# A change to a kernel

A Trainium2 kernel in Tile. Each change is traced through the code before it is run; then its result is given, and at the end why.

## The inputs

From the reference program:

~~~python
kernel_name = 'mk_xattn_ffn_d4_seqx_r8_cc85b9'
~~~

The reference program's inputs, by name, type and shape:

~~~text
x: float32 [32, 64, 128]
ctx_1024: float32 [32, 64, 128]
mask_Bx1xSxS2_ik0: int32 [32, 1, 64, 64]
L0_ffn_w1: float32 [512, 128]
L0_ffn_conv_w: float32 [512, 1, 3]
L0_ffn_conv_b: float32 [512]
L0_ffn_w2: float32 [128, 512]
L1_xattn_Wk: float32 [128, 128]
L1_xattn_Wq: float32 [128, 128]
L1_xattn_Wv: float32 [128, 128]
L1_xattn_Wu: float32 [128, 128]
L1_xattn_bu: float32 [128]
L1_ffn_Wg: float32 [128, 8]
L1_ffn_bg: float32 [8]
L1_ffn_W1: float32 [8, 128, 512]
L1_ffn_b1: float32 [8, 512]
L1_ffn_W2: float32 [8, 512, 128]
L1_ffn_b2: float32 [8, 128]
L2_xattn_Wq: float32 [16, 128, 8]
L2_xattn_Wk: float32 [16, 128, 8]
L2_xattn_Wv: float32 [16, 128, 8]
L2_xattn_Wo: float32 [128, 128]
L2_xattn_bo: float32 [128]
L2_ffn_phi: float32 [128, 64, 32]
L2_ffn_W: float32 [64, 128, 128]
L2_ffn_b: float32 [64, 128]
L3_xattn_Wq: float32 [128, 128]
L3_xattn_bq: float32 [128]
L3_xattn_Wk: float32 [128, 128]
L3_xattn_bk: float32 [128]
L3_xattn_Wv: float32 [128, 128]
L3_xattn_bv: float32 [128]
L3_xattn_Wo: float32 [128, 128]
L3_xattn_bo: float32 [128]
L3_ffn_proj_w: float32 [6, 128]
L3_ffn_anchors: float32 [6, 6]
L3_ffn_routing_temp: float32 []
L3_ffn_w1: float32 [6, 128, 64]
L3_ffn_w2: float32 [6, 64, 128]
~~~

## The kernel

This version passes the check below. Parts that the changes do not touch are left out, as marked.

~~~python
from contextlib import ExitStack
import concourse.bass as bass
import concourse.tile as tile
from concourse import mybir
from concourse._compat import with_exitstack
F32 = mybir.dt.float32
BF16 = mybir.dt.bfloat16
I32 = mybir.dt.int32
U32 = mybir.dt.uint32
AF = mybir.ActivationFunctionType
ALU = mybir.AluOpType
AX = mybir.AxisListType
P = 128
B, S, D = 32, 64, 128
NT = B * S // P
NG = 4
TG = NT // NG
# ... lines 18 to 22 left out
Z_LT, Z_I, Z_J, Z_K, Z_T, Z_P, Z_END = 0, 128, 256, 280, 288, 304, 305
R_BU, R_BO2, R_BO3, R_BG, R_AN, R_RT, R_END = 0, 128, 256, 384, 392, 428, 429
def _bc(ap, axis, n):
    u = ap.unsqueeze(axis)
    shape = list(u.shape)
    shape[axis] = n
    return u.to_broadcast(shape)
@with_exitstack
def tile_layers(ctx: ExitStack, tc: tile.TileContext, io, out):
    nc = tc.nc
    keep = ctx.enter_context(tc.tile_pool(name="keep", bufs=1, reuse_waits="tile"))
    small = ctx.enter_context(tc.tile_pool(name="small", bufs=4, reuse_waits="tile"))
    work = ctx.enter_context(tc.tile_pool(name="work", bufs=2, reuse_waits="tile"))
    dram = ctx.enter_context(tc.tile_pool(name="dram", bufs=1, space=bass.MemoryType.DRAM))
    ps_stack = ctx.enter_context(ExitStack())
    pools = [
        ps_stack.enter_context(tc.tile_pool(name=n, bufs=k, space=bass.MemoryType.PSUM, reuse_waits="tile"))
        for n, k in (("psb", 2), ("psm", 4))
    ]
    def bank(name):
        if len(pools) == 1:
            return banks2(name)[:, :512]
        return pools[1].tile([P, 512], F32, tag="m", name=name)
# ... lines 46 to 67 left out
    rows = keep.tile([P, R_END], F32, name="rows")
    vec = keep.tile([P, V_END], F32, name="vec")
    wat = keep.tile([P, 12, D], F32, name="wat")
    pe_at = [None]
    ident = con[:, C_ID : C_ID + P]
    ones = keep.tile([P, P], F32, name="ones")
# ... lines 74 to 115 left out
    def transposed(tiles, name):
        ps = bank(f"{name}_T")
        for t, a in enumerate(tiles):
            nc.tensor.transpose(ps[:, t * P : (t + 1) * P], a, ident)
        return ps
# ... lines 121 to 123 left out
        ps = transposed([xl[:, t, :] for t in range(TG)], f"{name}{g}")
# ... lines 125 to 127 left out
    def add_to(g, ps):
        nc.vector.tensor_tensor(
            X[g].rearrange("p t d -> p (t d)"), X[g].rearrange("p t d -> p (t d)"), ps, ALU.add
        )
# ... lines 132 to 141 left out
    f0 = f0_stack.enter_context(tc.tile_pool(name="f0p", bufs=1, side="right", reuse_waits="tile"))
# ... lines 143 to 149 left out
    half1 = {}
# ... lines 151 to 158 left out
    def l1_keys(g, cq, pool):
        ps = banks2(f"kv{g}")
# ... lines 161 to 171 left out
        ps = transposed(
            [ks[:, 2 * a : 2 * a + 2].rearrange("p h q u -> p (h q u)") for a in range(4)], f"kv{g}"
        )
        psv = ps.rearrange("p (a k b) -> p a k b", a=4, b=8)
        for h in range(2):
            half = slice(h * 64, h * 64 + 64)
# ... lines 178 to 180 left out
    def l1_scores(p, qs):
        sc = banks2(f"s1_{p}")
        for t2 in range(2):
            for h in range(2):
                for b2 in range(2):
                    half = slice(h * 64, h * 64 + 64)
                    b = 4 * (p % 2) + 2 * t2 + b2
                    pe_at[0] = nc.tensor.matmul(
                        sc[b2 * 64 : b2 * 64 + 64, h * 512 + t2 * 256 : h * 512 + t2 * 256 + 256],
                        qs[half, b, :],
                        kb1[p // 2][half, b].rearrange("p h m -> p (h m)"),
                        start=True,
                        stop=True,
                    )
        return sc.rearrange("p (n m) -> p n m", m=S)
    def l1_less(sc, pool, tag, name):
        mx = small.tile([P, 16], F32, tag="sm_x", name=f"{name}_x")
        nc.vector.tensor_reduce(mx, sc, AX.X, ALU.max)
        e = pool.tile([P, 16, S], F32, tag=tag, name=name)
        nc.vector.tensor_tensor(e, sc, _bc(mx, 2, S), ALU.subtract)
        return e
    def l1_turn(eT, e, h, name):
        ef = e.rearrange("p n m -> p (n m)")
        ps = transposed([ef[:, (4 * h + k) * P : (4 * h + k + 1) * P] for k in range(4)], name)
        nc.scalar.copy(eT[:, h].rearrange("p t a r -> p (t a r)"), ps)
# ... lines 206 to 216 left out
    def second_steps(pool):
        vt, sc_, e_, eT_, po_, o_ = {}, {}, {}, {}, {}, {}
        def load(g):
            vt[g] = pool.tile([P, 8, S], F32, tag="l1_vt", name=f"vt{g}", bufs=3)
            l1_load(vt[g], v_dram[g])
        def scores(p):
            sc_[p] = l1_scores(p, vt[p // 2])
        def largest(p):
            e_[p] = l1_less(sc_.pop(p), pool, "l1_ve", f"ve{p}")
        def expo(p):
            nc.scalar.activation(e_[p], e_[p], AF.Exp, scale=0.25)
        def turn(p):
            eT_[p] = pool.tile([P, 2, 2, 2, P], F32, tag="l1_veT", name=f"veT{p}", bufs=1)
            for h in range(2):
                l1_turn(eT_[p], e_[p], h, f"vt{p}_{h}")
        def values(p):
            ps = bank(f"vo{p}")
            for t2 in range(2):
                l1_values(ps, 2 * p + t2, eT_[p])
            po_[p] = pool.tile([P, 272], F32, tag="l1_vp", name=f"vo{p}")
            nc.scalar.copy(po_[p], ps[:, :272])
        def divide(p):
            g = p // 2
            if p % 2 == 0:
                o_[g] = pool.tile([P, TG, D], F32, tag="l1_vo", name=f"vo{g}", bufs=1)
            po = po_.pop(p).rearrange("p (n k) -> p n k", k=17)
# ... lines 243 to 245 left out
            nc.vector.tensor_tensor(o, po[:, :, :16], _bc(rz, 2, 16), ALU.mult)
        def project(g):
            ps = transposed([o_[g][:, t, :] for t in range(TG)], f"vp{g}")
            oT = work.tile([P, 512], F32, tag="oT", name=f"vp{g}_oT")
# ... lines 250 to 258 stand in the diff
        return lambda *todo: [f(p) for n, *ps in todo for f in steps if f.__name__ == n for p in ps]
    kd = {(ly, g): dram.tile([P, 512], F32, name=f"kd{ly}_{g}") for ly in (2, 3) for g in range(NG)}
    vd = {(ly, g): dram.tile([P, 8 * 8 * 18], F32, name=f"vd{ly}_{g}") for ly in (2, 3) for g in range(NG)}
    def keys16(ly, g, pool, vb):
        at = 1 + 4 * (ly - 1)
        cT = ctxT[:, g * 512 : (g + 1) * 512]
        ps = bank(f"a{ly}k{g}")
        nc.tensor.matmul(ps, wat[:, at, :], cT, start=True, stop=True)
        ks = pool.tile([P, 512], F32, tag=("l1_ks", "l1_vs")[g % 2], name=f"a{ly}kT{g}", bufs=1)
        if ly == 2:
            nc.scalar.copy(ks, ps)
        else:
            nc.scalar.activation(ks, ps, AF.Identity, bias=vec[:, V_BK : V_BK + 1])
        nc.scalar.dma_start(kd[ly, g], ks)
        for q in range(2):
            ps = bank(f"a{ly}v{g}_{q}")
            for b in range(4):
                c = (4 * q + b) * S
                for h in range(2):
                    nc.tensor.matmul(
                        ps[h * 64 : h * 64 + 64, b * D : (b + 1) * D],
                        cT[:, c : c + S],
                        wat[:, at + 1, :],
                        start=True,
                        stop=True,
                    )
            psv = ps.rearrange("p (b a h k) -> p b a h k", b=4, a=8, h=2)
            for h in range(2):
                half = slice(h * 64, h * 64 + 64)
                nc.scalar.copy(vb[half, 4 * q : 4 * q + 4, :, h, :8], psv[half, :, :, h, :])
        nc.scalar.dma_start(vd[ly, g], vb.rearrange("p b a h k -> p (b a h k)"))
# ... lines 290 to 293 left out
    cb3 = f0.tile([3, 512], BF16, name="cb3")
    w2q = f0.tile([P, 512], BF16, name="w2q")
    def mean_abs(name, pool):
# ... lines 297 to 299 left out
        nc.vector.tensor_reduce(s, w, AX.X, ALU.add, apply_absolute_value=True)
        ps = bank(f"{name}_p")
        nc.tensor.matmul(ps[:, :1], ones, s, start=True, stop=True)
        return w, ps
    def quantised(name, w, ps, q):
# ... lines 305 to 308 left out
        step = f0.tile([P, 1], F32, name=f"{name}_st")
        nc.vector.reciprocal(step, sc)
        nc.vector.tensor_scalar(w, w, sc, ROUND, ALU.mult, ALU.add)
        nc.vector.tensor_scalar(w, w, -ROUND, 1.0, ALU.add, ALU.min)
        nc.vector.tensor_scalar(q if q is not None else w, w, -1.0, None, ALU.max)
        return w, step
    def load_conv0():
        nc.sync.dma_start(
            w1k.rearrange("p k f -> p (k f)"), io["conv"][:, : 3 * 512].to_broadcast([P, 3 * 512])
        )
        return lambda w1: nc.gpsimd.tensor_tensor(w1k, w1k, _bc(w1, 1, 3), ALU.mult)
# ... lines 320 to 332 stand in the diff
        rc = small.tile([P, TG], F32, tag="q_r", name=f"{name}_r")
        nc.vector.reciprocal(rc, m)
        s = small.tile([P, TG], F32, tag="q_s", name=f"{name}_s")
        nc.vector.tensor_scalar(s, rc, 127.0, None, ALU.mult)
# ... lines 337 to 353 left out
    def tokens0(g):
        xq, s1, st1 = token_scales(g)
        for t in range(TG):
            nc.scalar.activation(
                xq[:, t, :], xq[:, t, :], AF.Identity, bias=round_c, scale=s1[:, t : t + 1]
            )
            nc.vector.tensor_scalar(
# ... lines 361 to 368 stand in the diff
        nc.scalar.copy(xp[:, 1], psv)
        nc.scalar.copy(xp[:, 2, :, : S - 1], psv[:, :, 1:])
        return xp
    with tc.tile_pool(name="dtw", bufs=1, reuse_waits="tile") as dp:
        db_stack = ExitStack()
        db = db_stack.enter_context(tc.tile_pool(name="dtwb", bufs=2, reuse_waits="tile"))
        vb16 = dp.tile([P, 8, 8, 2, 9], F32, name="vb16")
        at = dp.tile([B, S + 1], F32, name="at")
        nc.gpsimd.memset(at[:, S:], float(S - 1))
        nc.gpsimd.memset(at[:, 0:1], 0.0)
# ... lines 379 to 384 stand in the diff
        rw = dp.tile([P, 16, S], F32, name="rw")
        nc.sync.dma_start(rw.rearrange("p i j -> p (i j)"), io["rw"].to_broadcast([P, 16 * S]))
        nc.sync.dma_start(wat, io["wat"].rearrange("p (w e) -> p w e", e=D))
        nc.sync.dma_start(rows, io["rows"].to_broadcast([P, R_END]))
        nc.sync.dma_start(vec, io["vec"])
        cqs = []
        for k, tag in enumerate(("tb", "tc")):
            cq = dp.tile([P, 2, 4, P], F32, tag=tag, name=f"cq{k}")
# ... lines 393 to 398 left out
        for v in (vb1.rearrange("p b a h k -> p (b a h k)"), vb16.rearrange("p b a h k -> p (b a h k)")):
            n = v.shape[1] // P
            nc.scalar.activation(
                v.rearrange("p (n q) -> p n q", q=P), _bc(ones, 1, n), AF.Copy, scale=0.0
            )
        for h in range(2):
            half = slice(h * 64, h * 64 + 64)
            for v, b, a, k, x in ((vb1, B, 4, 16, 2.0), (vb16, 8, 8, 8, 1.0)):
                nc.scalar.activation(
                    v[half, :, :, h, k:],
                    ones[half, : b * a].rearrange("p (b a k) -> p b a k", a=a, k=1),
                    AF.Copy,
                    scale=x,
                )
# ... lines 413 to 419 stand in the diff
            psv = d2ps[h].rearrange("p (t j) -> p t j", j=S)
            csq = db.tile([P, 512], F32, tag="csq", name=f"csq{g}", bufs=2)
            cT = ctxT[:, g * 512 : (g + 1) * 512]
# ... lines 423 to 425 left out
            xm = db.tile([P, 512], F32, tag="xm", name=f"xm{g}")
            nc.scalar.activation(xm, pt, AF.Copy, scale=-2.0)
            xsq = db.tile([P, 512], F32, tag="xsq", name=f"xsq{g}", bufs=1)
            nc.scalar.activation(xsq, pt, AF.Square)
            for r in range(2):
                nc.tensor.matmul(
                    psv[r * 64 : r * 64 + 64, q * TG : (q + 1) * TG, :],
                    ones[:, :64],
# ... lines 434 to 437 left out
            for b in range(8):
# ... lines 439 to 444 left out
                nc.tensor.matmul(
                    dst, csq[:, b * S : (b + 1) * S], ones[:, :S], start=False, stop=b >= 6
                )
        start = len(nc.cur_bb.bb.instructions)
        for h in range(2):
            ps = d2ps[h]
            d2 = db.tile([P, 512], F32, tag="d2", name=f"d2s{h}", bufs=1)
            nc.vector.tensor_scalar(d2, ps, 0.0, None, ALU.max)
            sq = db.tile([P, 512], F32, tag="sq", name=f"sq{h}")
            nc.scalar.activation(sq, d2, AF.Sqrt)
            gi = db.tile([P, 512], I32, tag="gi", name=f"gi{h}", bufs=1)
            nc.vector.tensor_scalar(gi, d2.bitcast(I32), 1, None, ALU.logical_shift_right)
            nc.vector.tensor_scalar(gi, gi, -1.0, float(0x5F3759DF), ALU.mult, ALU.add)
            er = db.tile([P, 512], F32, tag="er", name=f"er{h}", bufs=1)
            nc.scalar.activation(er, sq, AF.Square)
# ... lines 460 to 467 stand in the diff
                    sq[r * 64 : r * 64 + 64, :].rearrange("p (t j) -> p t j", j=S),
                )
            if h == 0:
                w1, w1_sum = mean_abs("w1T", db)
                w2, w2_sum = mean_abs("w2T", db)
        start_sp = len(nc.cur_bb.bb.instructions)
        for q in range(4):
# ... lines 475 to 482 stand in the diff
        second = second_steps(db)
        for g in range(NG):
            l1_keys(g, cqs[g], dp)
        second(("load", 0))
        l1_padded(0, nc.sync)
        second(("load", 1))
        l1_padded(1, nc.sync)
        for g in range(2, NG):
            nc.gpsimd.memset(kb1[g], 0.0)
            l1_padded(g, nc.gpsimd)
        second(("scores", 0, 1), ("load", 2))
        keys16(2, 0, dp, vb16)
        keys16(2, 1, dp, vb16)
        part = dp.tile([P, 17, S + 1], F32, name="part")
        for i in range(S):
            up = small.tile([B, S], F32, tag="dtw_m", name=f"up{i}")
            nc.vector.tensor_tensor(up, cost[:, i, 1:], cost[:, i, :S], ALU.min)
            nc.vector.tensor_tensor_scan(
                cost[:, i + 1, 1:], up, dist[:, i, :], BIG, ALU.min, ALU.add
            )
            if i == 44:
                second(
                    ("largest", 0, 1), ("scores", 2, 3), ("expo", 0, 1), ("turn", 0), ("values", 0), ("turn", 1),
# ... lines 506 to 511 stand in the diff
        cxp = dp.tile([P, (S + 1) * (S + 1)], F32, tag="cost", name="cxp")
        cx = cxp[:, : NT * D].rearrange("p (t d) -> p t d", d=D)
        pblk = cxp[:, NT * D : 2 * NT * D].rearrange("p (t d) -> p t d", d=D)
        nc.sync.dma_start(
            cx.rearrange("p (g t) d -> p g t d", t=TG),
# ... lines 517 to 526 stand in the diff
        nc.vector.tensor_tensor(stp, cd, cu, ALU.min)
        nc.vector.tensor_tensor(stp, stp, cl, ALU.is_le)
        go = dp.tile([P, 16, S], F32, tag="tb", name="go")
        nc.vector.tensor_tensor(go, cd, cu, ALU.is_le)
        nc.vector.scalar_tensor_tensor(go, go, -0.75, rw, ALU.mult, ALU.add)
# ... lines 532 to 534 left out
        nc.vector.tensor_tensor_scan(stf, gof, gof, 0.0, ALU.max, ALU.max)
        nc.vector.memset(go[:, :, 0:1], 0.0)
        nc.vector.tensor_tensor(go[:, :, 1:], stp[:, :, 1:], stp[:, :, : S - 1], ALU.subtract)
        gob = dp.tile([B, S, S], F32, tag="bij", name="gob")
# ... lines 539 to 549 stand in the diff
            nc.vector.scalar_tensor_tensor(
# ... lines 551 to 562 stand in the diff
                nc.tensor.matmul(
                    ps[r * 64 : r * 64 + 64, k * NT : (k + 1) * NT],
                    at[:, k : k + S],
                    ident[:B, r:B:2],
                    start=True,
                    stop=True,
                )
        lohi = dp.tile([P, 2, NT], F32, name="lohi")
        nc.vector.tensor_copy(lohi, ps[:, : 2 * NT].rearrange("p (k t) -> p k t", k=2))
# ... lines 572 to 600 stand in the diff
        for engine in (mybir.EngineType.PE, mybir.EngineType.Pool, mybir.EngineType.SP):
            in_order(start_sp, engine)
        db_stack.close()
    aw = l1_stack.enter_context(tc.tile_pool(name="a1w", bufs=2, side="right", reuse_waits="tile"))
# ... lines 605 to 609 left out
    def project_steps(g, o, w, name, bias=None):
        oT = work.tile([P, 512], F32, tag="oT", name=f"{name}_oT")
        def turn():
            ps = transposed([o[:, t, :] for t in range(TG)], name)
            if bias is None:
                nc.scalar.copy(oT, ps)
            else:
                nc.scalar.activation(oT, ps, AF.Identity, bias=bias)
        def project():
            ps = bank(f"{name}_o")
            for t in range(TG):
                nc.tensor.matmul(
                    ps[:, t * D : (t + 1) * D], oT[:, t * P : (t + 1) * P], w, start=True, stop=True
                )
            add_to(g, ps)
        return [turn, project]
    def add_row(g, at):
        nc.gpsimd.tensor_tensor(X[g], X[g], _bc(rows[:, at : at + D], 1, TG), ALU.add)
    def l1_query_steps(g):
        v = {}
        def normalise():
            v["xl"] = norm(g, "n2", scalar=True)
            nc.vector.tensor_tensor(X[g], X[g], half1.pop(g), ALU.add)
        def turn_over():
            ps = transposed([v["xl"][:, t, :] for t in range(TG)], f"x1_{g}")
            v["xq"] = aw.tile([P, 4, 16, 8], F32, tag="xq", name=f"xq{g}", bufs=1)
            nc.scalar.copy(v["xq"], ps.rearrange("p (b q k) -> p q k b", q=4, k=16))
        def queries():
            ps = bank(f"q1_{g}")
            for q in range(4):
                nc.tensor.matmul(
                    ps[:, q * P : (q + 1) * P],
                    v["xq"][:, q].rearrange("p k b -> p (k b)"),
                    wat[:, 0, :],
# ... lines 644 to 646 left out
            qs = aw.tile([P, 8, 16, 4], F32, tag="qs", name=f"qs{g}", bufs=1)
            nc.scalar.copy(qs, ps.rearrange("p (q h u) -> p h u q", q=4, h=8))
            nc.sync.dma_start(q_dram[g].rearrange("h p r -> p h r"), qs.rearrange("p h u q -> p h (u q)"))
            qv_[g] = aw.tile([P, 8, S], F32, tag="qv", name=f"qv{g}")
            l1_load(qv_[g], q_dram[g])
        return [normalise, turn_over, queries]
    J0 = 14
# ... lines 654 to 659 stand in the diff
                eT_[p] = aw.tile([P, 2, 2, 2, P], F32, tag="eT1", name=f"t1_{p}_eT")
            l1_turn(eT_[p], e_[p], h, f"t1_{p}_{h}")
        p, odd = divmod(j, 2)
        if odd and 0 <= p < NT // 2:
            nc.scalar.activation(e_[p], e_[p], AF.Exp, scale=0.25)
        if odd and 0 <= p - 2 < NT // 2:
            ps = bank(f"v1_{p - 2}_v")
            for t2 in range(2):
                l1_values(ps, 2 * (p - 2) + t2, eT_[p - 2])
# ... lines 669 to 676 stand in the diff
            outs[g] = aw.tile([P, TG, D], F32, tag="o1", name=f"o1_{g}")
        psv = ps[:, :272].rearrange("p (n k) -> p n k", k=17)
        rz = small.tile([P, 16], F32, tag="sm_r", name=f"d1_{p}_r")
        nc.vector.reciprocal(rz, psv[:, :, 16])
        nc.vector.tensor_tensor(
            outs[g][:, 2 * (p % 2) : 2 * (p % 2) + 2, :].rearrange("p t (h k) -> p (t h) k", k=16),
            psv[:, :, :16],
            _bc(rz, 2, 16),
            ALU.mult,
        )
    for g in range(NG):
        for at, step in zip((9, 11, 12), l1_query_steps(g)):
            later.setdefault(4 * g + at - J0, []).append(step)
        out_steps = {}
        later.setdefault(4 * g + 8, []).insert(
            0, lambda g=g, d=out_steps: d.setdefault(g, project_steps(g, outs[g], wat[:, 3, :], f"u1_{g}"))[0]()
        )
        later.setdefault(4 * g + 9, []).insert(0, lambda g=g, d=out_steps: d.pop(g)[1]())
    with tc.tile_pool(name="f0", bufs=2, reuse_waits="tile") as fw:
        new_xpad(1, fw)
        act_, am2_ = {}, {}
        def hidden0(i):
            g, t = divmod(i, TG)
# ... lines 700 to 702 left out
            xp, act, am2 = group[g], act_[g], am2_[g]
            ps = bank(f"h0_{i}")
# ... lines 705 to 712 left out
            nc.tensor.matmul(ps, onesb[:3, :], cb3, start=False, stop=True)
# ... lines 714 to 722 left out
        def quantised0(i, _):
            g, t = divmod(i, TG)
            act = act_[g]
            s2, _ = scale2[g]
            nc.scalar.activation(
                act[:, t, :], act[:, t, :], AF.Identity, bias=round_c, scale=s2[:, t : t + 1]
# ... lines 729 to 732 left out
        def turn0(i, n2):
# ... lines 734 to 737 left out
            nc.scalar.copy(n2T, ps[:, :512])
            return n2T
        def out0(i, n2T):
            g, t = divmod(i, TG)
            ps = bank(f"o0_{i}")
# ... lines 743 to 750 left out
            nc.vector.scalar_tensor_tensor(
                X[g][:, t, :], ps[:, :D], scale2[g][1][:, t : t + 1], X[g][:, t, :], ALU.mult, ALU.add
            )
        scale2, val, xq0 = {}, {}, {}
        start = len(nc.cur_bb.bb.instructions)
        for i in range(NT + 7):
            if i < NT:
                hidden0(i)
            for lag, step in ((6, out0), (5, turn0), (4, quantised0)):
                if 0 <= i - lag < NT:
                    val[i - lag] = step(i - lag, val.pop(i - lag, None))
            g = i // TG + 1
# ... lines 763 to 769 stand in the diff
    w1e = we.tile([P, 8, 512], F32, name="w1e")
    w2e = we.tile([P, 8, 4, D], F32, name="w2e")
    b2e = we.tile([8, D], F32, name="b2e")
    nc.gpsimd.dma_start(b2e, io["b2"])
# ... lines 774 to 778 left out
    NS, TP = 23, 2 * TG
    sp = we_stack.enter_context(tc.tile_pool(name="srt", bufs=1, reuse_waits="tile"))
    srt = sp.tile([P, Z_END], F32, name="srtc")
    nc.sync.dma_start(srt, io["srt"])
    wg = sp.tile([P, 8], F32, name="wg")
    nc.sync.dma_start(wg, io["Wg"])
# ... lines 785 to 790 stand in the diff
    share = {}
    def top2(lg, n, tril, pool, name):
        gt = pool.tile([P, TG, n, n], F32, tag="tk_g", name=f"{name}_g")
        eq = pool.tile([P, TG, n, n], F32, tag="tk_e", name=f"{name}_e")
        other, own = _bc(lg, 2, n), _bc(lg, 3, n)
        nc.vector.tensor_tensor(gt, other, own, ALU.is_gt)
        nc.vector.tensor_tensor(eq, other, own, ALU.is_equal)
        nc.vector.tensor_tensor(
            eq.rearrange("p t a b -> p t (a b)"),
            eq.rearrange("p t a b -> p t (a b)"),
            _bc(tril, 1, TG),
            ALU.mult,
        )
        nc.vector.tensor_tensor(gt, gt, eq, ALU.add)
        rank = pool.tile([P, TG, n], F32, tag="tk_r", name=f"{name}_r")
        nc.vector.tensor_reduce(rank, gt, AX.X, ALU.add)
# ... lines 807 to 809 left out
        nc.vector.tensor_tensor(w, lg, _bc(m, 2, n), ALU.subtract)
# ... lines 811 to 813 left out
        nc.vector.tensor_reduce(z, w, AX.X, ALU.add)
        rz = small.tile([P, TG], F32, tag="tk_rz", name=f"{name}_rz")
        nc.vector.reciprocal(rz, z)
        nc.vector.tensor_tensor(w, w, _bc(rz, 2, n), ALU.mult)
        return rank, w
    def weights_T(w, n, pool, name, copy=nc.vector.tensor_copy):
        ps = bank(f"{name}_T")
# ... lines 821 to 823 left out
        copy(wT, ps[:n, :])
        return wT
    def gate_steps(g):
        ph, v = phase[g // 2], {}
        at = slice(g % 2 * TG, g % 2 * TG + TG)
# ... lines 829 to 835 stand in the diff
            nc.sync.dma_start(rows_[:, at, :], v["xl"])
        def turn_over():
            v["xT"] = norm_T(g, "n3", v["xl"])[1]
        def gate():
            ps = bank(f"gate{g}")
# ... lines 841 to 844 left out
            lg = sp.tile([P, TG, 8], F32, tag="lg", name=f"lg{g}", bufs=2)
            nc.vector.tensor_tensor(
                lg,
                ps[:, : TG * 8].rearrange("p (t e) -> p t e", e=8),
                _bc(rows[:, R_BG : R_BG + 8], 1, TG),
                ALU.add,
            )
            nc.vector.tensor_scalar(lg, lg, 1.0 / (1.0 + 1e-6), None, ALU.mult)
            rank, w = top2(lg, 8, con[:, C_T8 : C_T8 + 64], sp, f"tk1_{g}")
            oh = ph["oh"][:, at]
            for c in range(2):
                nc.vector.tensor_scalar(oh[:, :, c, :], rank, float(c), None, ALU.is_equal)
            nc.vector.tensor_tensor(ph["a"][:, at], oh[:, :, 0, :], oh[:, :, 1, :], ALU.add)
            wo = sp.tile([P, TG, 2, 8], F32, tag="wo", name=f"wo{g}")
            nc.vector.tensor_tensor(wo, oh, _bc(w, 2, 2), ALU.mult)
            wk = small.tile([P, TG, 2], F32, tag="wk", name=f"wk{g}", bufs=4)
            nc.vector.tensor_reduce(wk, wo, AX.X, ALU.add)
            share[g] = w, wk
        return [normalise, turn_over, gate]
    def sort_steps(h):
        ph = phase[h]
        def places():
# ... lines 867 to 877 stand in the diff
                )
            n_e = ps[:, TP * 8 : end]
            cmp = sp.tile([P, 8, 8], F32, tag="cmp", name=f"cmp{h}")
            nc.vector.tensor_tensor(cmp, _bc(n_e, 2, 8), _bc(srt[:, Z_K : Z_K + 8], 1, 8), ALU.is_gt)
            te = sp.tile([P, 8], F32, tag="te", name=f"te{h}")
            nc.vector.tensor_reduce(te, cmp, AX.X, ALU.add)
            nc.vector.tensor_tensor(
                cmp, _bc(te, 1, 8), con[:, C_T8 : C_T8 + 64].rearrange("p (a b) -> p a b", b=8), ALU.mult
            )
            tb = sp.tile([P, 8], F32, tag="tb", name=f"tb{h}")
            nc.vector.tensor_reduce(tb, cmp, AX.X, ALU.add)
            pos = sp.tile([P, TP, 8], F32, tag="pos", name=f"pos{h}")
            nc.vector.scalar_tensor_tensor(
                pos,
                _bc(tb, 1, TP),
                128.0,
                ps[:, : TP * 8].rearrange("p (t e) -> p t e", e=8),
                ALU.mult,
                ALU.add,
            )
            po = sp.tile([P, TP, 2, 8], F32, tag="po", name=f"po{h}")
            nc.vector.tensor_tensor(po, ph["oh"], _bc(pos, 2, 2), ALU.mult)
            pf = sp.tile([P, TP, 2], F32, tag="pf", name=f"pf{h}")
            nc.vector.tensor_reduce(pf, po, AX.X, ALU.add)
            pu = ph["pos"] = small.tile([P, TP, 2], U32, tag="pu", name=f"pu{h}", bufs=2)
            nc.vector.tensor_copy(pu, pf)
            ti = sp.tile([P, TP * 2], I32, tag="ti", name=f"ti{h}")
# ... lines 905 to 907 left out
            tf = ph["tf"] = sp.tile([P, TP * 2], F32, tag="tf", name=f"tf{h}")
            nc.vector.tensor_copy(tf, ti)
            rf = ph["rf"] = sp.tile([P, TP * 2], F32, tag="rf", name=f"rf{h}")
            nc.vector.scalar_tensor_tensor(
                rf, tf, -128.0, pf.rearrange("p t c -> p (t c)"), ALU.mult, ALU.add
            )
            last = sp.tile([P, 8], F32, tag="last", name=f"last{h}")
            nc.vector.tensor_tensor(last, tb, te, ALU.add)
            ge = sp.tile([1, NS, 8], F32, tag="ge", name=f"ge{h}")
            nc.vector.tensor_tensor(ge, _bc(iota_j[:1], 2, 8), _bc(last[:1], 1, NS), ALU.is_ge)
            ef = sp.tile([1, NS + 1], F32, tag="ef", name=f"ef{h}")
            nc.vector.memset(ef, 0.0)
            nc.vector.tensor_reduce(ef[:, :NS], ge, AX.X, ALU.add)
            nc.vector.tensor_scalar(ef, ef, 7.0, 512.0, ALU.min, ALU.mult)
            ei = ph["ei"] = sp.tile([1, NS + 1], I32, tag="ei", name=f"ei{h}", bufs=2)
            nc.vector.tensor_copy(ei, ef)
            own = sp.tile([8, 2, 8], F32, tag="own", name=f"own{h}")
            nc.vector.tensor_tensor(own[:, 0], tb[:8], ident[:8, :8], ALU.mult)
            nc.vector.tensor_tensor(own[:, 1], last[:8], ident[:8, :8], ALU.mult)
            lim = sp.tile([8, 2], F32, tag="lim", name=f"lim{h}")
            nc.vector.tensor_reduce(lim, own, AX.X, ALU.add)
            te1 = sp.tile([8, 2, NS], F32, tag="te1", name=f"te1_{h}")
            nc.vector.tensor_scalar(te1[:, 0], iota_j[:8], lim[:, 0:1], None, ALU.is_ge)
# ... lines 931 to 933 left out
            ph["te"] = te1
        def slots_of():
            r = ph["r"] = sp.tile([P, TP * 2, P], BF16, tag="r", name=f"r{h}")
            nc.vector.tensor_tensor(
                r, _bc(srt[:, Z_I : Z_I + P], 1, TP * 2), _bc(ph["rf"], 2, P), ALU.is_equal
            )
            cj = sp.tile([P, TP * 2, NS], BF16, tag="cj", name=f"cj{h}")
            nc.vector.tensor_tensor(cj, _bc(iota_j, 1, TP * 2), _bc(ph["tf"], 2, NS), ALU.is_equal)
            c = ph["c"] = sp.tile([P, TP * 2, 2, NS], BF16, tag="c", name=f"c{h}")
            nc.vector.tensor_scalar(c[:, :, 0, :], cj, srt[:, Z_P : Z_P + 1], None, ALU.mult)
            nc.vector.tensor_tensor(
                c[:, :, 1, :], cj, _bc(srt[:, Z_T : Z_T + TP * 2], 2, NS), ALU.mult
# ... lines 946 to 974 left out
    def paced(ins):
        if pe_at[0] is not None:
            tc.add_manual_dep(
                ins.ins,
                pe_at[0].ins.name,
                mybir.DependencyInfo(mybir.DependencyClass.Sync, mybir.DependencyReason.DATA),
                reason="pace",
            )
# ... lines 983 to 1028 left out
        at = (9, 11, 12) if g % 2 == 0 else (9, 11, 12, 14, 15, 16, 17, 18) if g == 1 else (9, 12, 13, 15, 16, 18)
        for k, step in zip(at, steps):
# ... lines 1031 to 1066 left out
    kv16 = {2: kv_buffers(2, kv_stack)}
    with tc.tile_pool(name="f1w", bufs=2, reuse_waits="tile") as fw, tc.tile_pool(name="f1g", bufs=1, reuse_waits="tile") as fg:
# ... lines 1069 to 1097 left out
        def turn_hidden(n):
            h, j, m, t = tile_of(n)
            s = hs.pop(n)
# ... lines 1101 to 1106 left out
        def outputs(n):
            h, j, m, t = tile_of(n)
            if t == 0:
                yo[m] = bank(f"y1_{m}")
            a = hT.pop(n)
# ... lines 1112 to 1119 left out
            if t == TG - 1 or j == NS - 1:
                nt = t + 1
                y = fw.tile([P, TG, D], F32, tag="ys", name=f"ys{m}")
                nc.vector.tensor_copy(
                    y[:, :nt].rearrange("p t d -> p (t d)"), yo.pop(m)[:, : nt * D]
# ... lines 1125 to 1129 left out
        def add_biases1(g):
            wT = weights_T(share[g][0], 8, fw, f"tk1_{g}")
            ps = bank(f"b2_{g}")
# ... lines 1133 to 1136 left out
            add_to(g, ps)
# ... lines 1138 to 1149 left out
            ahead.setdefault(n, []).append(lambda g=g: add_biases1(g))
        q2 = queries16(2, wat[:, 4, :], R_BO2)
        for k, step in enumerate(q2[1]):
            ahead.setdefault(2 * NS - 2 + 2 * k, []).append(lambda step=step: step(0))
# ... lines 1154 to 1160 stand in the diff
            for step in later.pop(LAST + n, []) + ahead.pop(n, []):
                step()
            if n < 2 * NS:
                h, j, m, t = tile_of(n)
# ... lines 1165 to 1173 left out
        for n in sorted(ahead):
            for step in ahead.pop(n):
                step()
# ... lines 1177 to 1182 left out
    nmr = fa.tile([P, NC, NT], F32, name="nmr")
    dm = fa.tile([P, NC, NT], F32, name="dm")
    fac = fa.tile([P, NC, NT], F32, name="fac")
# ... lines 1186 to 1189 left out
    def logits(c, g):
        ps = banks2(f"l{c}_{g}")
# ... lines 1192 to 1200 left out
        at = slice(g * TG, (g + 1) * TG)
# ... lines 1202 to 1208 left out
        nc.scalar.copy(lg.rearrange("p t s -> p (t s)"), ps)
# ... lines 1210 to 1238 left out
    def attention16(ly, q16, wo, bv=None, mask=None, after=None, before={}):
        qTs, (normalise, turn_over, queries) = q16
        kbs, vbs = kv16[ly]
        with tc.tile_pool(name=f"a{ly}", bufs=2, reuse_waits="tile", side="right") as aw:
            os_, es, eTs, later = {}, {}, {}, {}
            po = [None]
            def scores(i):
# ... lines 1246 to 1257 left out
                for h in range(2):
                    for b2 in range(2):
                        half = slice(h * 64, h * 64 + 64)
# ... lines 1261 to 1286 left out
            def values(i):
# ... lines 1288 to 1341 left out
    with tc.tile_pool(name="mask", bufs=1, reuse_waits="tile", side="right") as mp:
# ... lines 1343 to 1348 left out
        attention16(2, q2, wat[:, 7, :], mask=(identb, mb), after=first_logits,
            before={
# ... lines 1351 to 1375 left out
    def turn(c, g):
# ... lines 1377 to 1403 left out
    def slots(s):
        c, g = divmod(s, NG)
        sl = fb.tile([P, 2, TG, CS], F32, tag="sl", name=f"sl{s}", bufs=2)
        ps = [banks2(f"s{s}_{r}") for r in range(2)]
        for k in range(TG):
            for r in range(2):
                half = slice(r * 64, r * 64 + 64)
# ... lines 1411 to 1420 left out
    def experts(s):
        c, g = divmod(s, NG)
        sl, y = sls.pop(s), ybuf[s % 2]
        for h in range(2):
# ... lines 1425 to 1435 left out
            copy = nc.scalar.copy if h == 0 or (s + 1) % NG == 2 else nc.vector.tensor_copy
# ... lines 1437 to 1472 left out
        at = slice(g * TG, (g + 1) * TG)
# ... lines 1474 to 1493 left out
        ps = bank(f"csT{g}")
# ... lines 1495 to 1500 left out
        csT = work.tile([64, 512], F32, tag="oT", name=f"csT{g}")
        nc.scalar.copy(csT, ps[:64, :])
        ps = bank(f"cb{g}")
# ... lines 1504 to 1587 left out
    pools.extend(
        ctx.enter_context(tc.tile_pool(name=f"{n}3", bufs=k, space=bass.MemoryType.PSUM, reuse_waits="tile"))
# ... lines 1590 to 1605 left out
    def experts3(g):
# ... lines 1607 to 1651 left out
        def project():
# ... lines 1653 to 1665 left out
    kv16[3] = kv_buffers(3, ctx)
# ... lines 1667 to 1673 left out
        after=experts3,
    )
def _arrays(i):
# ... lines 1677 to 1703 left out
    for at, name in ((V_BQ, "bq"), (V_BK, "bk"), (V_BV, "bv")):
        vec[:, at] = i[f"L3_xattn_{name}"]
    a["vec"] = vec
    srt = np.zeros((P, Z_END), f)
# ... lines 1708 to 1718 left out
    rows = np.zeros((1, R_END), f)
# ... lines 1720 to 1724 left out
    rows[0, R_RT] = i["L3_ffn_routing_temp"]
    a["rows"] = rows
    wat = [i[f"L1_xattn_W{k}"].T for k in "qkvu"]
# ... lines 1728 to 1759 left out
~~~

## The check

Each version is built for the chip and then run in the instruction-level simulator with its race detector on. The run must end, and the outputs must be finite and agree with the reference within bounds. A version can fail by a data race, a semaphore race, a deadlock, NaN or inf, wrong values, a read of memory that it has not written, or a refusal by the build. The simulator fills memory that was never written with NaN and refuses most reads of bytes that still belong to an earlier tile. Tile gives a tile its slot at its first write; tiles of one tag take their slots in the order in which the code first writes them, while other ready work may be reordered; a deadlock over slots is found when the kernel is built. The race detector takes semaphore waits and drains, with what follows from them, as order. Queue order serves between TensorE's matmuls and transposes, except in the row-tile case below; on another engine it does not order a compute instruction's write after an earlier compute instruction's read, whatever the distance. It also counts as data races, when nothing orders them, two engines on one PSUM bank and 32-partition quadrant, reads included; two matmuls from different row tiles of one tiling mode into one bank and quadrant; and two Pool instructions in which different Q7 cores both read or both write the same 16 partitions, the cores being counted from each operand's start partition. A wait on an engine's compute instruction covers its earlier compute instructions. Most reads of SBUF or PSUM bytes last written under another tensor's name are refused, padding included.

## Change 1, to the kernel above

~~~diff
--- before.py
+++ after.py
@@ -250,9 +250,13 @@
             nc.scalar.copy(oT, ps)
             ps = bank(f"vp{g}_o")
             for t in range(TG):
-                at = ps[:, t * D : (t + 1) * D]
-                nc.tensor.matmul(at, oT[:, t * P : (t + 1) * P], wat[:, 3, :], start=True, stop=False)
-                nc.tensor.matmul(at, ones[:1, :], rows[:1, R_BU : R_BU + D], start=False, stop=True)
+                nc.tensor.matmul(
+                    ps[:, t * D : (t + 1) * D],
+                    oT[:, t * P : (t + 1) * P],
+                    wat[:, 3, :],
+                    start=True,
+                    stop=True,
+                )
             half1[g] = keep.tile([P, TG, D], F32, tag=f"xT{g}", name=f"half1_{g}")
             nc.scalar.copy(half1[g].rearrange("p t d -> p (t d)"), ps)
         steps = (load, scores, largest, expo, turn, values, divide, project)
@@ -320,13 +324,12 @@
     def bias0(pool, parts):
         cb = pool.tile([1, 512], F32, tag="l1_ks", name="cb", bufs=1)
         nc.sync.dma_start(cb, io["conv"][:, 3 * 512 :])
-        def step(k):
+        for k in range(3):
             part = parts.tile([1, 512], BF16, name=f"cb_{k}", bufs=1)
             nc.scalar.copy(part, cb)
-            nc.scalar.dma_start(cb3[k : k + 1, :], part)
+            nc.sync.dma_start(cb3[k : k + 1, :], part)
             if k < 2:
                 nc.gpsimd.tensor_tensor(cb, cb, part, ALU.subtract)
-        return step
     def scales(am, name):
         m = small.tile([P, TG], F32, tag="q_m", name=f"{name}_m")
         nc.vector.tensor_scalar(m, am, EPS_Q, None, ALU.max)
@@ -361,8 +364,7 @@
                 xq[:, t, :], xq[:, t, :], ROUND, st1[:, t : t + 1], ALU.subtract, ALU.mult
             )
         return xq
-    def turn_tokens0(g, xq):
-        ps = transposed([xq[:, t, :] for t in range(TG)], f"n1_{g}")
+    def turn_tokens0(g, ps):
         xp = xpads[g % 2]
         psv = ps.rearrange("p (b s) -> p b s", s=S)
         nc.vector.tensor_copy(xp[:, 0, :, 1:], psv[:, :, : S - 1])
@@ -379,6 +381,7 @@
         cost = dp.tile([P, (S + 1) * (S + 1)], F32, tag="cost", name="cost")[:B].rearrange(
             "b (i j) -> b i j", j=S + 1
         )
+        bias0(dp, db)
         nc.gpsimd.memset(cost[:, 0, :], BIG)
         nc.gpsimd.memset(cost[:, :, 0:1], BIG)
         nc.gpsimd.memset(cost[:, 0, 0:1], 0.0)
@@ -413,7 +416,6 @@
         dist = dp.tile([B, S, S], F32, tag="bij", name="dist")
         d_dram = dram.tile([B, S, S], F32, name="d_dram")
         conv0 = load_conv0()
-        cb_step = bias0(dp, db)
         d2ps = [bank(f"d2_{h}") for h in range(2)]
         for g in range(NG):
             h, q = divmod(g, 2)
@@ -460,8 +462,6 @@
             nc.vector.tensor_tensor(er, er, d2, ALU.subtract)
             nc.vector.tensor_tensor(er, er, gi.bitcast(F32), ALU.mult)
             nc.vector.scalar_tensor_tensor(sq, er, -0.5, sq, ALU.mult, ALU.add)
-            if h == 0:
-                cb_step(0)
             for r in range(2):
                 nc.sync.dma_start(
                     d_dram[16 * h : 16 * h + 16].rearrange("(t r) i j -> r i t j", r=2)[r],
@@ -475,8 +475,6 @@
             nc.sync.dma_start(dist[:, q * 16 : q * 16 + 16], d_dram[:, q * 16 : q * 16 + 16])
         _, step2 = quantised("w2T", w2, w2_sum, w2q)
         w1q, step1 = quantised("w1T", w1, w1_sum, None)
-        cb_step(1)
-        cb_step(2)
         conv0(w1q)
         db_stack.close()
         db = db_stack.enter_context(tc.tile_pool(name="dtwv", bufs=2, reuse_waits="tile"))
@@ -506,6 +504,7 @@
                     ("values", 1),
                 )
                 keys16(2, 2, dp, vb16)
+                keys16(2, 3, dp, vb16)
             if i % 16 == 15:
                 q = i // 16
                 nc.sync.dma_start(part[q * 32 : q * 32 + 32], cost[:, q * 16 : q * 16 + 17, :])
@@ -517,10 +516,10 @@
             io["ctx"].rearrange("(g t p) d -> p g t d", t=TG, p=P),
         )
         second(
-            ("largest", 2, 3), ("divide", 0, 1), ("load", 3), ("scores", 4, 5), ("expo", 2, 3), ("project", 0),
-            ("turn", 2), ("values", 2), ("turn", 3), ("values", 3),
+            ("largest", 2, 3), ("divide", 0, 1), ("load", 3), ("scores", 4, 5), ("expo", 2, 3), ("turn", 2),
+            ("values", 2), ("turn", 3), ("values", 3), ("project", 0),
         )
-        keys16(2, 3, dp, vb16)
+        keys16(3, 0, dp, vb16)
         iota = con[:, C_IO : C_IO + S]
         cd, cu, cl = part[:, :16, :S], part[:, :16, 1:], part[:, 1:, :S]
         stp = dp.tile([P, 16, S], F32, tag="tc", name="stp")
@@ -539,11 +538,9 @@
         for q in range(3, -1, -1):
             nc.sync.dma_start(gob[:, q * 16 : q * 16 + 16, :], go[q * 32 : q * 32 + 32])
         second(
-            ("largest", 4, 5), ("divide", 2, 3), ("scores", 6, 7), ("expo", 4, 5), ("project", 1), ("turn", 4),
-            ("values", 4), ("turn", 5), ("values", 5),
+            ("largest", 4, 5), ("divide", 2, 3), ("scores", 6, 7), ("expo", 4, 5), ("turn", 4), ("values", 4), ("turn", 5),
+            ("values", 5), ("project", 1),
         )
-        nc.scalar.activation(pblk, _bc(ones, 1, NT), AF.Copy, scale=0.0)
-        keys16(3, 0, dp, vb16)
         keys16(3, 1, dp, vb16)
         for i in range(S - 1, 0, -1):
             junk = small.tile([B, S], F32, tag="dtw_m", name=f"jk{i}")
@@ -551,12 +548,16 @@
                 junk, iota[:B], at[:, i + 1 : i + 2], gob[:, i, :], ALU.is_le, ALU.mult,
                 accum_out=at[:, i : i + 1],
             )
-            if i == 20:
-                second(
-                    ("largest", 6, 7), ("divide", 4, 5), ("expo", 6, 7), ("project", 2), ("turn", 6), ("values", 6),
-                    ("turn", 7), ("values", 7),
-                )
+            if i == 58:
+                second(("largest", 6, 7), ("expo", 6, 7), ("turn", 6), ("values", 6), ("turn", 7), ("values", 7))
+            if i == 48:
+                second(("divide", 4, 5))
+                nc.scalar.activation(pblk, _bc(ones, 1, NT), AF.Copy, scale=0.0)
+            if i == 32:
+                second(("project", 2))
                 keys16(3, 2, dp, vb16)
+            if i == 16:
+                second(("divide", 6, 7), ("project", 3))
         ps = bank("ends")
         for k in range(2):
             for r in range(2):
@@ -572,29 +573,32 @@
         pa = dp.tile([P, NT, S], F32, tag="tb", name="pa")
         pb = dp.tile([P, NT, S], F32, tag="tc", name="pb")
         al = {}
-        for g in range(NG + 1):
-            if g < NG:
-                gt = slice(g * TG, (g + 1) * TG)
-                io_b = _bc(iota, 1, TG)
-                nc.vector.tensor_tensor(pa[:, gt], io_b, _bc(lohi[:, 0, gt], 2, S), ALU.is_ge)
-                nc.vector.tensor_tensor(pb[:, gt], io_b, _bc(lohi[:, 1, gt], 2, S), ALU.is_le)
-                for r in range(2):
-                    half = slice(r * 64, r * 64 + 64)
-                    eng = nc.gpsimd if r and g > 1 else nc.vector
-                    eng.tensor_tensor(pblk[half, gt, half], pa[half, gt], pb[half, gt], ALU.mult)
-                al[g] = bank(f"al{g}")
-                for t in range(TG):
-                    k = g * TG + t
-                    nc.tensor.matmul(
-                        al[g][:, t * D : (t + 1) * D], pblk[:, k, :], cx[:, k, :], start=True, stop=True
-                    )
-            if g:
-                add_to(g - 1, al[g - 1])
-            if g == 2:
-                second(("divide", 6, 7), ("project", 3))
-                keys16(3, 3, dp, vb16)
-            if g == 1:
-                group = {0: turn_tokens0(0, tokens0(0))}
+        def path(g):
+            gt = slice(g * TG, (g + 1) * TG)
+            io_b = _bc(iota, 1, TG)
+            nc.vector.tensor_tensor(pa[:, gt], io_b, _bc(lohi[:, 0, gt], 2, S), ALU.is_ge)
+            nc.vector.tensor_tensor(pb[:, gt], io_b, _bc(lohi[:, 1, gt], 2, S), ALU.is_le)
+            for r in range(2):
+                half = slice(r * 64, r * 64 + 64)
+                nc.vector.tensor_tensor(pblk[half, gt, half], pa[half, gt], pb[half, gt], ALU.mult)
+            al[g] = bank(f"al{g}")
+            for t in range(TG):
+                k = g * TG + t
+                nc.tensor.matmul(
+                    al[g][:, t * D : (t + 1) * D], pblk[:, k, :], cx[:, k, :], start=True, stop=True
+                )
+        path(0)
+        path(1)
+        add_to(0, al[0])
+        keys16(3, 3, dp, vb16)
+        xq = tokens0(0)
+        add_to(1, al[1])
+        ps = transposed([xq[:, t, :] for t in range(TG)], "n1_0")
+        path(2)
+        group = {0: turn_tokens0(0, ps)}
+        path(3)
+        for g in range(2, NG):
+            add_to(g, al[g])
         nc.vector.tensor_copy(identb, ident)
         in_order(start, mybir.EngineType.DVE)
         in_order(start, mybir.EngineType.Activation)
@@ -654,6 +658,9 @@
     later = {}
     qv_, e_, eT_, outs = {}, {}, {}, {}
     def l1_turn_of(j):
+        p, odd = divmod(j, 2)
+        if not odd and 0 <= p < NT // 2:
+            e_[p] = l1_less(l1_scores(p, qv_[p // 2]), aw, "sm_e1", f"s1_{p}")
         p, h = divmod(j - 2, 2)
         if 0 <= p < NT // 2:
             if h == 0:
@@ -669,8 +676,6 @@
             l1_divide(p - 2, ps)
         for step in later.pop(j, []):
             step()
-        if not odd and 0 <= p < NT // 2:
-            e_[p] = l1_less(l1_scores(p, qv_[p // 2]), aw, "sm_e1", f"s1_{p}")
     def l1_divide(p, ps):
         g = p // 2
         if p % 2 == 0:
@@ -763,7 +768,10 @@
             if i % TG == 0 and g < NG:
                 xq0[g] = tokens0(g)
             if i % TG == 2 and g < NG:
-                group[g] = turn_tokens0(g, xq0.pop(g))
+                xq = xq0.pop(g)
+                group[g] = turn_tokens0(g, transposed([xq[:, t, :] for t in range(TG)], f"n1_{g}"))
+            if i < NG:
+                nc.gpsimd.tensor_tensor(half1[i], half1[i], _bc(rows[:, R_BU : R_BU + D], 1, TG), ALU.add)
             l1_turn_of(i - J0)
     we_stack = ctx.enter_context(ExitStack())
     we = we_stack.enter_context(tc.tile_pool(name="we", bufs=1, reuse_waits="tile"))
@@ -785,6 +793,10 @@
     b1e = sp.tile([8, 512], F32, name="b1e")
     nc.sync.dma_start(b1e, io["b1"])
     iota_j = srt[:, Z_J : Z_J + NS]
+    before = sp.tile([P, P], BF16, name="before")
+    nc.scalar.copy(before, srt[:, Z_LT : Z_LT + P])
+    every = sp.tile([P, P], BF16, name="every")
+    nc.gpsimd.memset(every, 1.0)
     xn_dram = [dram.tile([TP * P, D], F32, name=f"xn_dram{h}") for h in range(2)]
     y_dram = [dram.tile([NS * P, D], F32, name=f"y_dram{h}") for h in range(2)]
     phase = [{} for _ in range(2)]
@@ -829,7 +841,7 @@
         def normalise():
             if g % 2 == 0:
                 ph["oh"] = sp.tile([P, TP, 2, 8], F32, tag="oh", name=f"oh{g}", bufs=2)
-                ph["a"] = sp.tile([P, TP + 1, 8], F32, tag="asg", name=f"asg{g}", bufs=2)
+                ph["a"] = sp.tile([P, TP + 1, 8], BF16, tag="asg", name=f"asg{g}", bufs=2)
                 nc.gpsimd.memset(ph["a"][:, TP], 0.0)
             v["xl"] = norm(g, "n3", scalar=True)
             rows_ = xn_dram[g // 2].rearrange("(t p) d -> p t d", p=P)
@@ -867,11 +879,11 @@
             a = ph["a"].rearrange("p t e -> p (t e)")
             end = (TP + 1) * 8
             ps = bank(f"pre{h}")
-            nc.tensor.matmul(ps[:, :end], srt[:, Z_LT : Z_LT + P], a, start=True, stop=False)
+            nc.tensor.matmul(ps[:, :end], before, a, start=True, stop=False)
             for t in range(TP):
                 nc.tensor.matmul(
                     ps[:, (t + 1) * 8 : end].rearrange("p (t e) -> p t e", e=8),
-                    ones,
+                    every,
                     _bc(ph["a"][:, t], 1, TP - t),
                     start=False,
                     stop=(t == TP - 1),
@@ -1154,7 +1166,7 @@
         for k in range(2):
             for b in range(8):
                 ahead.setdefault(3 + 12 * k + b, []).append(
-                    lambda k=k, b=b: nc.gpsimd.memset(kv16[2][0][k][:, b], 0.0)
+                    lambda k=k, b=b: paced(nc.gpsimd.memset(kv16[2][0][k][:, b], 0.0))
                 )
             ahead.setdefault(11 + 12 * k, []).append(lambda k=k: load_kv(2, k, kv16[2]))
         for n in range(2 * NS + 3):
~~~

### Trace

1. The hunks in diff order.
   - `project`: the K=1 bias matmul goes; `half1[g]` is copied without `R_BU`.
   - `bias0`: runs inline, its `cb3` writes move to `nc.sync`, and it is called before the `cost` memsets. Tags: `l1_ks` in `dp`, `cb_k` parts in `db`.
   - `turn_tokens0` takes a PSUM bank.
   - `keys16` calls shift; the `second(...)` lists are reordered.
   - `pblk` zeroing moves to i == 48; backward-loop steps now sit at 58, 48, 32 and 16.
   - `path(g)` replaces the final loop; all `pblk` products go to VectorE.
   - `l1_turn_of`: scores and `l1_less` move to the top.
   - The f0 loop adds `rows` to `half1[i]` on Pool for i < NG.
   - `before` and `every` are new BF16 tiles; `ph["a"]` becomes BF16.
   - The kv memsets are wrapped in `paced`.

2. Does each `half1` get its bias exactly once before use? The old matmul added `rows[:1, R_BU:...]` to every token of all four tiles. The new Pool add uses `_bc(rows[:, R_BU : R_BU + D], 1, TG)`, shape [128, 4, 128], equal to `half1[i]`. `rows` is filled on all partitions by `to_broadcast([P, R_END])`. The adds come at i = 0, 1, 2, 3. The reader is `half1.pop(g)` in `normalise`, keyed 4g+9-14, reached when i - 14 equals it: i = 9, 13, 17, 21. All four dictionary entries exist at i = 0, since `project(3)` is at loop index 16 of the backward walk. Both operands are in SBUF, so Pool may take them. Value and order agree.

3. `bias0`. Program order: sync DMA into `cb`; k=0 ACT copy to `cb_0`, sync DMA to `cb3[0:1]`, Pool `cb - cb_0`; k=1 the same; k=2 copy and DMA. Could SP wait on itself? The DMA of `cb_0` waits for the ACT copy, which waits for the earlier `cb` DMA; the DMA of `cb_1` waits for ACT, which waits for Pool, which waits for `cb_0`. The chain only runs backwards in program order. `db` is already open, `cb3` is allocated above, and the next `l1_ks` tile, the `ks` of `l1_keys`, is written after the last read of `cb`. The reader of `cb3` is `onesb[:3, :], cb3` in the f0 loop, much later.

4. The reordered `second` steps, by slots. `l1_vp` has the pool's bufs=2, `l1_vo` and `l1_veT` have 1, `l1_ve` has 2.
   - At 44: `vo0`, `vo1` written. Next list: `divide` 0, 1 read them, then `vo2`, `vo3`, then `project(0)` reads `o_[0]`.
   - Next list: `divide` 2, 3 write `o_[1]`, after `project(0)` released `o_[0]`; then `vo4`, `vo5`, `project(1)`.
   - At i == 58: `values(6)` writes `vo6`, while `vo4` and `vo5` are read only by `divide(4)`, `divide(5)` at i == 48.

5. Does that last point deadlock? The ACT copy into `vo6` must wait until `divide(4)` on VectorE has run. `in_order(start, ...)` appears to keep VectorE and ACT in program order. VectorE from there: `largest` 6, 7 (need the scores from PE, issued in the previous list), the walk 58 to 49, then `divide(4)`. `divide(4)` reads `vo4`, copied by ACT before `vo6`, and writes `o_[2]`, whose slot `project(1)` frees through PE before `values(6)`. The walk instructions use `at`, `gob`, `iota` and `dtw_m` tiles, none from ACT or PE work after `vo6`. So VectorE reaches `divide(4)` unaided, `vo6` proceeds, and `vo7` follows `divide(5)`. The ACT queue stalls ten iterations, nothing more. PE may stall on `m` banks behind ACT, but VectorE needs no such bank here.

6. Later steps: at 32 `project(2)` reads `o_[2]`; at 16 `divide(6, 7)` writes `o_[3]` after that release; then `project(3)`. The range 63..1 contains all four indices. For `l1_ve`: `ve6` takes the slot of `ve4`, last read by `turn(4)` in the previous list. For `veT`: `eT7` waits for `values(6)`, earlier on PE.

7. `keys16` coverage: (2,0), (2,1), (2,2), (2,3), then (3,0), (3,1), (3,2), (3,3). Every pair once. `vb16` is one tile, so each refill waits for the preceding `vd` DMA through tracked dependences. The `ks` tags alternate by g % 2; (2,3) after (2,2) uses the other tag. A tag reused, as at (3,0) after (2,2), waits for that `kd` DMA, which waits for ACT.

8. Is `pblk` zero before `path`? The zeroing at i == 48 writes columns 2048..4095 of `cxp` (4225 columns); the `cx` DMA writes 0..2047, disjoint. It follows `vo7` on ACT, which step 5 shows to finish. `path(0)` comes after the loop, and the VectorE product is a tracked write after that write. `pblk[half, gt, half]` fills both diagonal blocks for r = 0, 1 and leaves zeros elsewhere.

9. Banks in the tail, four slots under tag `m`. First writes: `ends`, `al0`, `al1`, k-bank, v0, v1, `n1_0`, `al2`, `al3`. v0 can take `ends` (freed by the `lohi` copy), v1 `al0` (freed by `add_to(0)`, before `keys16(3, 3)`), `n1_0` any of `al1`, k, v0. VectorE: path 0, path 1, add 0, tokens, add 1, path 2, copy from `n1_0`, path 3, adds 2 and 3. PE: `al2` after the transposes, which need `xq` from earlier VectorE and ACT work. No edge points forward. `tokens0(0)` reads `X[0]` after `add_to(0)`, as it must. Readers and PE writers stay in separate banks except through tracked waits.

10. `l1_turn_of`. At j = 0: `e_[0]` needs `qv_[0]`, set at 12-14 = -2. At j = 4: `qv_[1]`, set at 2. At j = 12: `qv_[3]`, set at 10. `sm_e1` has two slots: `e_[p]` at j = 2p takes that of `e_[p-2]`, last read by the h=1 turn at j = 2p-1. At j = 2p the code now writes `e_[p]` before turning `e_[p-1]`; these are different slots. Exp of p at 2p+1 precedes its turn at 2p+2. `p, odd` is recomputed before its later use. Negative j fails `0 <= p`.

11. BF16 counts. `ph["a"]` holds sums of two one-hot values, 0 or 1, exact in BF16. `every` is 1.0. `before` is a copy of the `Z_LT` table; its filling lines are left out, but its name and width are those of a triangle of 0 and 1. Both operands of each matmul are BF16 and PSUM sums in fp32, so the counts are exact. The first matmul covers all 72 columns with start=True. Any other reader of `ph["a"]` is in left-out lines. The pool gains 512 B and loses 256 B per partition; the total cannot be formed.

12. `paced(nc.gpsimd.memset(...))`: it uses `ins.ins` and the last stored PE matmul, which precedes the memset in program order. The edge points backwards, so no cycle; the memset keeps its place before `load_kv` at 11 + 12k.

13. Weighing. No certain fault appears. The riskiest new access is the `vo6` write at i == 58 with both `l1_vp` slots live; it is closed by `second(("divide", 4, 5))` at i == 48, which depends on nothing after it. Remaining risk lies in unprinted lines such as `in_order` and the space totals. The forecast is a pass.

Verdict before the run: it passes the check (chance of passing: 82 in 100).

### Result

The version passed the check.

## Why change 1 passed

A near version deadlocked:

~~~text
DeadlockException: Deadlock detected!
Tile vo2_1503 (needed by I-1506, InstTensorTensor from kernel.py::246) is waiting for a slot of tag 'l1_vo' of pool 'dtwv' (bufs=1); all of that tag's slots are held by vo1_1449.
Tile vo6_1395 (needed by I-1396, InstTensorCopy from kernel.py::237) is waiting for a slot of tag 'l1_vp' of pool 'dtwv' (bufs=2); all of that tag's slots are held by vo4_1281, vo5_1313.
If the tiles on a line above must be live at the same time, raise bufs= for their tag or give some of them another tag.
  line 1767, in kernel: with tile.TileContext(nc) as tc:
~~~

From that version to this one:

~~~diff
--- before.py
+++ after.py
@@ -539,6 +539,6 @@
             nc.sync.dma_start(gob[:, q * 16 : q * 16 + 16, :], go[q * 32 : q * 32 + 32])
         second(
-            ("largest", 4, 5), ("scores", 6, 7), ("expo", 4, 5), ("turn", 4), ("values", 4), ("turn", 5),
-            ("values", 5),
+            ("largest", 4, 5), ("divide", 2, 3), ("scores", 6, 7), ("expo", 4, 5), ("turn", 4), ("values", 4), ("turn", 5),
+            ("values", 5), ("project", 1),
         )
         keys16(3, 1, dp, vb16)
@@ -552,8 +552,8 @@
                 second(("largest", 6, 7), ("expo", 6, 7), ("turn", 6), ("values", 6), ("turn", 7), ("values", 7))
             if i == 48:
-                second(("divide", 2, 3), ("project", 1))
+                second(("divide", 4, 5))
                 nc.scalar.activation(pblk, _bc(ones, 1, NT), AF.Copy, scale=0.0)
             if i == 32:
-                second(("divide", 4, 5), ("project", 2))
+                second(("project", 2))
                 keys16(3, 2, dp, vb16)
             if i == 16:
@@ -593,9 +593,10 @@
         keys16(3, 3, dp, vb16)
         xq = tokens0(0)
+        add_to(1, al[1])
         ps = transposed([xq[:, t, :] for t in range(TG)], "n1_0")
         path(2)
         group = {0: turn_tokens0(0, ps)}
         path(3)
-        for g in range(1, NG):
+        for g in range(2, NG):
             add_to(g, al[g])
         nc.vector.tensor_copy(identb, ident)
~~~

The tightest place is the copy into `vo6` at `i == 58`. Tag `l1_vp` has two slots, then held by `vo4` and `vo5`, so the copy waits for `divide(4)` and everything behind it on ScalarE waits too. `divide(4)` must first write `vo2` of tag `l1_vo`, which has `bufs=1`. That slot is `vo1`'s until `project(1)` has transposed it.

This version issues `("divide", 2, 3)` and `("project", 1)` in the list before the loop, ahead of `values(6)`. At 48, `second(("divide", 4, 5))` then depends on nothing behind `vo6`.

The near version issued `("divide", 2, 3), ("project", 1)` at 48, after `values(6)`, and `divide(4)` at 32. Its message names both waits: `vo2` for `vo1`, and `vo6` for `vo4`, `vo5`. The link closing the ring is not in the message. Likely it is this: `values(7)` on TensorE needs `eT_[7]`, whose ScalarE copies stand behind the `vo6` copy, and the transposes of `project(1)` stand behind `values(7)`. The rule about slots and their release is from the message and the stated check; the order comes from the code, with the body of `in_order` left out.

On a chip. No chip run of this version is shown, and a pass in the simulator leaves that open.

The trace in hindsight. Step 5 decided it: it followed `vo6` to `divide(4)`, then `o_[2]`, then `project(1)` ahead of `values(6)`. Both pairs are those of the near version's message.

One detail there is false: "the walk 58 to 49". The `if i == 58` list follows the walk instruction of index 58, and the `if i == 48` list follows that of 48, so the walk instructions between are 57 to 48, still ten. The argument stands.

Step 5 rested on the left-out body of `in_order`. Step 11 rested on the left-out filling of `Z_LT`, on unseen readers of `ph["a"]` and on a space total that could not be formed. The pass settles the space and the values for the test's inputs, and that no slot cycle exists in this version.

To carry over. When steps that share small-`bufs` tags are moved, follow each first write to the read that frees its slot, through every further tag that read's instruction needs, and check that each freeing read is issued before the queues it uses can stall on that write.
